# A change to a kernel

A Trainium2 kernel in raw Bass. Each change is traced through the code before it is run; then its result is given, and at the end why.

## The inputs

From the reference program:

~~~python
kernel_name = 'mk_adj_preln_d2_adj_r2_5ba231'
_drawn_inputs = setup_inputs
def setup_inputs(seed: int=0):
    np.random.seed(seed)
    _w = jnp.asarray
    def _rec_inputs():
        import jax
        import jax.numpy as jnp
        _gk = jax.random.key(seed)
        x = -0.0002928 + 1 * jax.random.normal(jax.random.fold_in(_gk, 1), (8, 1024, 256), jnp.float32)
        _a = jax.random.bernoulli(jax.random.fold_in(_gk, 2), 0.00195312, (1024, 1024))
        _a = jnp.logical_or(_a, jnp.swapaxes(_a, -1, -2))
        _a = jnp.logical_or(_a, jnp.eye(1024, dtype=bool))
        adj = _a.astype(jnp.int32)
        return (x, adj)
    x, adj = _rec_inputs()
    def _L0_gnn_setup():
        import jax, jax.numpy as jnp
        import numpy as np
        D_MODEL = 256
        NUM_HEADS = 8
        D_HEAD = D_MODEL // NUM_HEADS
        B, N = (4, 1024)
        key = jax.random.key(seed)
        ks = jax.random.split(key, 10)
        s = 1.0 / np.sqrt(D_MODEL)
        inp = {'h': jax.random.normal(ks[0], (B, N, D_MODEL), dtype=jnp.float32), 'adj': jax.random.randint(ks[1], (N, N), 0, 2, dtype=jnp.int32), 'Wq': jax.random.uniform(ks[2], (D_MODEL, D_MODEL), jnp.float32, -s, s), 'bq': jax.random.uniform(ks[3], (D_MODEL,), jnp.float32, -s, s), 'Wk': jax.random.uniform(ks[4], (D_MODEL, D_MODEL), jnp.float32, -s, s), 'bk': jax.random.uniform(ks[5], (D_MODEL,), jnp.float32, -s, s), 'Wv': jax.random.uniform(ks[6], (D_MODEL, D_MODEL), jnp.float32, -s, s), 'bv': jax.random.uniform(ks[7], (D_MODEL,), jnp.float32, -s, s), 'Wo': jax.random.uniform(ks[8], (D_MODEL, D_MODEL), jnp.float32, -s, s), 'bo': jax.random.uniform(ks[9], (D_MODEL,), jnp.float32, -s, s)}
        return inp
    _L0_gnn_all = _L0_gnn_setup()
    _L0_gnn_in = {k: v for k, v in _L0_gnn_all.items() if k in ('Wq', 'bq', 'Wk', 'bk', 'Wv', 'bv', 'Wo', 'bo')}
    del _L0_gnn_all
    def _L1_gnn_setup():
        import jax, jax.numpy as jnp
        import numpy as np
        B, K, DIN, DOUT = (32, 64, 256, 256)
        key = jax.random.key(seed)
        k1, k2, k3, k4 = jax.random.split(key, 4)
        x = jax.random.normal(k1, (B, K, DIN), dtype=jnp.float32)
        adj = jax.random.randint(k2, (K, K), 0, 2, dtype=jnp.int32)
        W = jax.random.normal(k3, (DOUT, 2 * DIN), dtype=jnp.float32) * 0.02
        b = jax.random.normal(k4, (DOUT,), dtype=jnp.float32) * 0.02
        return {'x': x, 'adj': adj, 'W': W, 'b': b}
    _L1_gnn_all = _L1_gnn_setup()
    _L1_gnn_in = {k: v for k, v in _L1_gnn_all.items() if k in ('W', 'b')}
    del _L1_gnn_all
    return {'x': x, 'adj': adj, 'L0_gnn_Wq': _L0_gnn_in['Wq'], 'L0_gnn_bq': _L0_gnn_in['bq'], 'L0_gnn_Wk': _L0_gnn_in['Wk'], 'L0_gnn_bk': _L0_gnn_in['bk'], 'L0_gnn_Wv': _L0_gnn_in['Wv'], 'L0_gnn_bv': _L0_gnn_in['bv'], 'L0_gnn_Wo': _L0_gnn_in['Wo'], 'L0_gnn_bo': _L0_gnn_in['bo'], 'L1_gnn_W': _L1_gnn_in['W'], 'L1_gnn_b': _L1_gnn_in['b']}
def setup_inputs(seed=0):
    import zlib
    import numpy as np
    out = dict(_drawn_inputs(seed))
    spreads = {}
    factors = {'L0_gnn_Wq': 5.952,
     'L0_gnn_bq': 8.0,
     'L0_gnn_Wk': 5.825,
     'L0_gnn_bk': 8.0,
     'L0_gnn_bv': 2.727}
    for name, (base, spread) in spreads.items():
        noise = np.random.default_rng([zlib.crc32(name.encode()), seed]).standard_normal(out[name].shape)
        drawn = base * np.exp(spread * noise) if base else spread * noise
        out[name] = jnp.asarray(drawn.astype(out[name].dtype))
    for name, factor in factors.items():
        out[name] = (out[name] * factor).astype(out[name].dtype)
    return out
~~~

## The kernel

This version passes the check below. Parts that the changes do not touch are left out, as marked.

~~~python
from contextlib import ExitStack
import concourse.bass as bass
from concourse import mybir
F32 = mybir.dt.float32
F16 = mybir.dt.float16
F8 = mybir.dt.float8e4
BF16 = mybir.dt.bfloat16
I32 = mybir.dt.int32
ALU = mybir.AluOpType
ACT = mybir.ActivationFunctionType
B, N, D = 8, 1024, 256
HEADS, DH = 8, 32
P = 128
NT = N // P
KC = D // P
GH = P // DH
QB = 4
QK_DMAS = 2 * 4
UNITS = HEADS * NT
BLOCKS = UNITS // 8
W_SCALE = 64.0
SCALE = float(DH) ** -0.5
EPS = 1e-5
NEG = -1e30
WQ, WK, WV, WO, WI = 0, D, 2 * D, 3 * D, 4 * D
W_COLS = 6 * D
TERMS = [(0, 0), (0, 1), (1, 0)]
def unit(u):
    return (u // 8) % 2, u // 16, (u // 2) % GH, u % 2
FRONT = ((17, 18, 20, 22), (27, 30, 33, 37), (43, 45, 49, 50), (52, 53, 54, 55))
TAIL = (31, 47, 1, 15)
SUMS = (28, 29, 32, 34, 35, 36, 38, 39)
PV = (10, 11, 12, 13, 14, 15, 15, 16)
FRONT_ALONE = tuple(tuple(8 + 4 * n + i for i in range(4)) for n in range(4))
TAIL_ALONE = (None, None, 1, 5)
SUMS_ALONE = tuple(range(17, 25))
PV_ALONE = (10, 10, 10, 10, 11, 11, 11, 11)
ADJ = (3, 4, 5, 6, 7, 11, 15, 19)
WEIGHTS = 2
ARRIVE, CLEAR = 21, 24
class Plan:
    def __init__(self, prev, own, front, front_steps=FRONT, tail_steps=TAIL, sums=SUMS, last_pv=PV, steps=UNITS):
        self.prev, self.own, self.front = prev, own, front
        self.front_steps, self.tail_steps, self.last_pv, self.steps = front_steps, tail_steps, last_pv, steps
        self.relus, self.split = ((-4, -3), -2) if own else ((-4, -4), -3)
        self.tails = [2, 3] * prev + [0, 1] * own
        fronts = range(4) if front else ()
        self.norms = sorted([("front", n) for n in fronts] + [("tail", m) for m in self.tails], key=self.turn_step)
        pieces = [(self.turn_step(j), "h", j) for j in self.norms]
        for n in fronts:
            pieces += [(at, kind, n) for at, kind in zip(front_steps[n][1:], "qkv")]
        for m in self.tails:
            pieces += [(tail_steps[m], "o", m), (tail_steps[m] + 10, "m", 2 * m), (tail_steps[m] + 11, "m", 2 * m + 1)]
        if prev:
            pieces += [(s, "a", i) for i, s in enumerate(sums)]
        self.pieces = sorted(pieces, key=lambda p: p[0])
        assert len({p[0] for p in pieces}) == len(pieces) and self.pieces[-1][0] < steps - 3
        self.copies = [p[1:] for p in self.pieces if p[1] in "ma"]
    def turn_step(self, job):
        return self.front_steps[job[1]][0] if job[0] == "front" else self.tail_steps[job[1]] + 9
    def fill(self, kind, index):
        return [p[1:] for p in self.pieces].index((kind, index)) + 1
    def messages(self, tile):
        return [p[2] for p in self.pieces if p[1] == "m"].index(tile) + 1
    def piece_at(self, s, kind, offset=0):
        return [p[2] for p in self.pieces if p[0] == s - offset and p[1] == kind]
    def norms_at(self, s, offset):
        return [(i, j) for i, j in enumerate(self.norms) if self.turn_step(j) == s - offset]
    def exists(self, i):
        return self.prev if i < 0 else self.own
    def unit_at(self, s, offset=0):
        return [u for u in (s - offset,) if self.exists(u) and u < UNITS]
    def sums_at(self, s):
        return [k for k in range(-1, BLOCKS) if self.exists(k) and 8 * k + 9 == s]
    def pv_at(self, s, offset=0):
        found = []
        for k in range(-2, BLOCKS):
            tiles = [t for t in range(NT) if 8 * k + (self.last_pv if k == -1 else PV)[t] == s - offset]
            if self.exists(k) and tiles:
                found.append((k, tiles))
        return found
    def blocks_at(self, s, offset):
        return [k for k, tiles in self.pv_at(s, offset) if tiles[-1] == NT - 1]
    def totals(self):
        norms, tails = len(self.norms), len(self.tails)
        out = {"stats": 2 * norms, "moments": 2 * norms, "side": len(self.pieces),
               "x0": 16 * ((norms + 1) // 2), "x1": 16 * (norms // 2)}
        out |= {n: norms for n in ("vareps", "rstd", "negmean", "relu", "hhi", "hlo", "ht")}
        out |= {n: tails for n in ("xbias", "x1done")}
        out |= {n: 2 * tails for n in ("m32", "msghi", "msglo", "self", "scaled", "base")}
        if self.prev:
            out |= {"sum32": NT, "result": NT, "stored": 64}
        if self.own:
            out |= {n: UNITS for n in ("scores", "masked", "exp", "copy0", "copy1")}
            out |= {n: BLOCKS for n in ("pv", "invunit", "inv", "invtp", "invt", "o32", "ohi", "olo")}
            out |= {"tp": 2 * UNITS, "qk1": 16 * QK_DMAS, "vop0": 16, "vop1": 16}
        if self.front:
            out |= {"qk32": 8, "qkhi": 8, "qklo": 8, "v32": 4, "v": 4, "qkept": 64, "kkept": 64, "vkept": 64,
                    "qk0": 16 * QK_DMAS * (1 if self.own else 2)}
        return {n: v for n, v in out.items() if v}
class Round:
    def __init__(self, plan, now, was=None, before=None):
        self.plan, self.now, self.was, self.before = plan, now, was, before
    def known(self, name, n):
        return n > 0 or self.was is not None and name in self.before.totals()
    def count(self, name, n):
        if n > 0:
            return self.now[name], n
        return self.was[name], self.before.totals()[name] + n
    def of(self, i):
        return self.now if i >= 0 else self.was
def buffer(u):
    return 1 if u % UNITS == UNITS - 1 else u % UNITS % 3
def buffer_before(u):
    return {0: -4, 1: -1, 2: -2, UNITS - 1: UNITS - 3}.get(u, u - 3)
def gnn_kernel(nc, x, adj, w_t, b_qk, b_v, b_o, b_msg, ident, qk_dram, v_dram, out):
    with ExitStack() as ctx:
        def sb(name, shape, dt):
            return ctx.enter_context(nc.sbuf_tensor(name, shape, dt))
        def pb(name, shape, dt):
            return ctx.enter_context(nc.psum_tensor(name, shape, dt))
# ... lines 122 to 128 left out
        minus_half = sb("minus_half", [P, 2], F32)
        mask_add = sb("mask_add", [P, NT, N], BF16)
        adj_t = sb("adj_t", [P, NT, N], F8)
        deg = sb("deg", [P, NT], F32)
        q_op = sb("q_op", [P, HEADS, N], F16)
        k_op = sb("k_op", [P, HEADS, N], F16)
        v_op = sb("v_op", [P, KC, NT, P], F32)
        qk16 = sb("qk16", [P, 2, 2, KC, 2 * P], F16)
        v32 = sb("v32", [P, 2, D], F32)
        probs = sb("probs", [P, 3, N], F32)
        probs_t = sb("probs_t", [P, 2, GH, NT, 2 * P], F32)
        neg_max = sb("neg_max", [P, UNITS], F32)
        row_sum = sb("row_sum", [P, UNITS], F32)
        inv_unit = sb("inv_unit", [P, 8], F32)
        inv_sum = sb("inv_sum", [P, 2, GH, DH], F32)
        o32 = sb("o32", [P, 2 * P], F32)
        o16 = sb("o16", [P, 2, KC, N], F16)
        x_in = sb("x_in", [P, 2, 2, D], F32)
        x1 = sb("x1", [P, 2, D], F32)
        stats = sb("stats", [P, 16, 6], F32)
        mean_var = sb("mean_var", [P, 16, 2], F32)
        var_eps = sb("var_eps", [P, 16], F32)
        rstd = sb("rstd", [P, 16], F32)
        neg_mean = sb("neg_mean", [P, 16], F32)
        h32 = sb("h32", [P, 2, D], F32)
        h16 = sb("h16", [P, 2, 2, D], F16)
        h_t = sb("h_t", [P, 2, KC, 2 * P], F16)
        qk32 = sb("qk32", [P, KC, 2 * P], F32)
        msg16 = sb("msg16", [P, NT, 2, D], F16)
        m32 = sb("m32", [P, 2, 2 * D], F32)
        base = sb("base", [P, NT, D], F32)
        adj_raw = probs_t[:, 0, :, :, :].bitcast(I32).rearrange("p h k q -> p (h k q)")\
                                        .rearrange("p (t n) -> p t n", t=NT)
        adj16 = probs_t[:, 1, 0, 0:4, :].bitcast(F16).rearrange("p k q -> p (k q)").rearrange("p (t n) -> p t n", t=2)
        w_raw = probs[:, :, :].rearrange("p a n -> p (a n)").rearrange("p (c n) -> p c n", c=KC)
# ... lines 164 to 168 left out
        def sem(name):
            sems[name] = ctx.enter_context(nc.semaphore(name))
            return sems[name]
# ... lines 172 to 184 left out
        round_sems = (
# ... lines 186 to 212 left out
            "qklo",
            "v32",
            "v",
            "qkept", "kkept",
            "vkept",
            "xbias",
            "x1done",
            "m32",
            "msghi",
            "msglo",
            "self",
            "scaled",
            "base",
            "sum32",
            "result",
            "stored",
            "qk0",
            "qk1",
            "vop0", "vop1",
        )
        sets = [{name: sem(f"s_{name}_{i}") for name in round_sems} for i in range(2)]
        s_arrive = sem("s_arrive")
        go = {e: sem(f"s_go_{e}") for e in ("pe", "act", "dve", "sp")}
        def x1_of(plan, m):
            return x1 if plan.own or m == 2 else v32
        def h_lo(eng, r, order):
            eng.wait_ge(r.now["hhi"], order + 1)
            eng.tensor_tensor(h16[:, 1, :, :], h32[:, :, :], h16[:, 0, :, :],
                              ALU.subtract).then_inc(r.now["hlo"], 1)
        def qk_lo(eng, r, n, which):
            eng.wait_ge(r.now["qkhi"], 2 * n + which + 1)
            eng.tensor_tensor(qk16[:, which, 1, :, :], qk32[:, :, :], qk16[:, which, 0, :, :],
                              ALU.subtract).then_inc(r.now["qklo"], 1)
        def o_lo(eng, r, k):
            at = slice(2 * P * (k % BLOCKS // 2), 2 * P * (k % BLOCKS // 2) + 2 * P)
            eng.wait_ge(*r.count("ohi", k + 1))
            eng.tensor_tensor(o16[:, 1, k % 2, at], o32[:, :], o16[:, 0, k % 2, at],
                              ALU.subtract).then_inc(r.of(k)["olo"], 1)
        def message_lo(eng, r, tile):
            copy = m32[:, r.plan.copies.index(("m", tile)) % 2, :]
            eng.wait_ge(r.now["msghi"], r.plan.messages(tile))
            eng.tensor_tensor(msg16[:, tile, 1, :], copy[:, D:2 * D], msg16[:, tile, 0, :],
                              ALU.subtract).then_inc(r.now["msglo"], 1)
        def own_terms(eng, r, tile):
            i = r.plan.messages(tile)
            copy = m32[:, r.plan.copies.index(("m", tile)) % 2, 0:D]
            eng.wait_ge(r.now["m32"], i)
            eng.tensor_tensor(copy, copy, bias_msg[:, :], ALU.add).then_inc(r.now["self"], 1)
            eng.wait_ge(r.now["self"], i)
            eng.tensor_scalar(copy, copy, deg[:, tile:tile + 1], 1.0 / W_SCALE, ALU.mult,
                              ALU.mult).then_inc(r.now["scaled"], 1)
            eng.wait_ge(r.now["scaled"], i)
            if r.plan.prev and tile == 0:
                eng.wait_ge(r.now["stored"], 64)
            eng.tensor_tensor(base[:, tile, :], copy, x1_of(r.plan, tile // 2)[:, tile % 2, :],
                              ALU.add).then_inc(r.now["base"], 1)
        def side_bank(plan, kind, index):
            return side_ps if plan.own or plan.fill(kind, index) % 2 == 0 else s_ps[:, 1, 512:1024]
        x_t = x.rearrange("b (t p) c -> b p t c", p=P)
        out_t = out.rearrange("b (t p) c -> b p t c", p=P)
        qk_rows = [qk_dram[which].rearrange("a g p n -> p (a g) n") for which in range(2)]
        v_rows = v_dram.rearrange("(t p) c -> p t c", p=P)
        front_only = Plan(prev=False, own=False, front=True, front_steps=FRONT_ALONE, steps=40)
        middle = Plan(prev=True, own=True, front=True)
        last = Plan(prev=True, own=True, front=False)
        SETUP = Round(front_only, sets[1])
        FIRST = Round(Plan(prev=False, own=True, front=True), sets[0], sets[1], front_only)
        MIDDLE = [Round(middle, sets[b], sets[1 - b], middle) for b in range(2)]
        LAST = Round(last, sets[1], sets[0], middle)
        REST = Round(Plan(prev=True, own=False, front=False, tail_steps=TAIL_ALONE, sums=SUMS_ALONE,
                          last_pv=PV_ALONE, steps=40), sets[0], sets[1], last)
        def arrive(eng):
            eng.sem_inc(s_arrive, 1)
        def let_go(eng, name):
            eng.wait_ge(go[name], 1)
            eng.sem_clear(go[name])
        block = ctx.enter_context(nc.Block())
        @block.sync
        def _(sp):
            def load_x(r, i, b):
                kind, n = r.plan.norms[i]
                plan, place = (r.plan, i - 2) if i >= 2 else (r.before, i - 2)
                if plan:
                    before, m = plan.norms[place]
                    if before == "front":
                        sp.wait_ge(*r.count("relu", i - 1))
                    else:
                        done = plan.tails.index(m) + 1 - (0 if i >= 2 else len(plan.tails))
                        sp.wait_ge(*r.count("x1done", done))
                batch = b + 1 if kind == "front" else (b - 1 if n >= 2 else b)
                sp.dma_start(x_in[:, i % 2, :, :],
                             x_t[bass.ds(batch, 1), :, 2 * n:2 * n + 2, :].rearrange("b p t c -> p (b t) c")
                             ).then_inc(r.now[("x0", "x1")[i % 2]], 16)
            def keep_qk(r, n, which):
                if n == 0 and r.plan.own:
                    sp.wait_ge(r.now["qk1"], 16 * QK_DMAS)
                sp.wait_ge(r.now["qklo"], 2 * n + which + 1)
                sp.dma_start(qk_rows[which][:, :, 2 * P * n:2 * P * n + 2 * P],
                             qk16[:, which, :, :, :].rearrange("p a g n -> p (a g) n")
                             ).then_inc(r.now[("qkept", "kkept")[which]], 16)
            def keep_v(r, n):
                if n == 0 and r.plan.own:
                    sp.wait_ge(r.now["vop0"], 16)
                    sp.wait_ge(r.now["vop1"], 16)
                sp.wait_ge(r.now["v"], n + 1)
                sp.dma_start(v_rows[:, 2 * n:2 * n + 2, :], v32[:, :, :]).then_inc(r.now["vkept"], 16)
            def load_qk(r, g, done, nodes=slice(0, N)):
                for rows, (q_part, k_part) in enumerate([(0, 0), (0, 1), (1, 0), (1, 1)]):
                    for which, part, to in ((0, q_part, q_op), (1, k_part, k_op)):
                        sp.dma_start(to[DH * rows:DH * rows + DH, GH * g:GH * g + GH, nodes],
                                     qk_dram[which, part, g].rearrange("(h p) n -> p h n", p=DH)[:, :, nodes]
                                     ).then_inc(done, 16)
            def load_v(r, g):
                sp.wait_ge(*r.count("vkept", 0))
                if r.known("pv", g - 1):
                    sp.wait_ge(*r.count("pv", g - 1))
                sp.dma_start(v_op[:, g, :, :], v_rows[:, :, P * g:P * g + P]).then_inc(r.now[("vop0", "vop1")[g]], 16)
            def store(r, i, b):
                sp.wait_ge(r.now["result"], 2 * i + 2)
                sp.dma_start(out_t[bass.ds(b - 1, 1), :, 2 * i:2 * i + 2, :].rearrange("b p t c -> p (b t) c"),
                             base[:, 2 * i:2 * i + 2, :]).then_inc(r.now["stored"], 16)
            def a_round(r, b):
                for i in range(0 if r is SETUP else 2):
                    load_x(r, i, b)
                if r.plan.own:
                    if r.known("scores", 0):
                        sp.wait_ge(*r.count("scores", 0))
                    load_qk(r, 1, r.now["qk1"])
                for s in range(r.plan.steps):
                    for g in range(KC):
                        if r.plan.own and s == PV[-1] - 16 + 8 * g + 1:
                            load_v(r, g)
                    for i, _ in r.plan.norms_at(s, -2):
                        if i + 2 < len(r.plan.norms):
                            load_x(r, i + 2, b)
                    for n in r.plan.piece_at(s, "q", 2):
                        keep_qk(r, n, 0)
                    for n in r.plan.piece_at(s, "k", 2):
                        keep_qk(r, n, 1)
                    for n in r.plan.piece_at(s, "v", 2):
                        keep_v(r, n)
                    if r is SETUP and s == FRONT_ALONE[1][3] + 2:
                        sp.wait_ge(r.now["qkept"], 32)
                        sp.wait_ge(r.now["kkept"], 32)
                        load_qk(r, 0, r.now["qk0"], slice(0, N // 2))
                    for i in r.plan.piece_at(s, "a", 2):
                        if i % 2:
                            store(r, i // 2, b)
                    if r.was and s == ARRIVE:
                        arrive(sp)
                if r.plan.front:
                    sp.wait_ge(r.now["qkept"], 64)
                    sp.wait_ge(r.now["kkept"], 64)
                    if r.plan.own:
                        sp.wait_ge(r.now["scores"], UNITS - 8)
                    load_qk(r, 0, r.now["qk0"], slice(N // 2 if r is SETUP else 0, N))
                if r.was:
                    let_go(sp, "sp")
# ... lines 371 to 388 left out
        def _(pe):
            def adj_transposes(t):
                pe.wait_ge(s_adj16, t + 1)
                if t >= 2:
                    pe.wait_ge(s_adjt, t - 1)
                bank = t_ps[:, t % 2, :].bitcast(F16)
                for j in range(NT):
                    mm = pe.transpose(bank[:, P * j:P * j + P], adj16[:, t % 2, P * j:P * j + P], ident16[:, :])
                mm.then_inc(s_adjtp, 1)
# ... lines 398 to 411 left out
            def transposes(r, u):
                pe.wait_ge(*r.count("exp", u + 1))
                for half in range(2):
                    if r.known("copy0", u):
                        pe.wait_ge(*r.count(("copy0", "copy1")[half], u))
                    for j in range(4):
                        k = 4 * half + j
                        mm = pe.transpose(t_ps[:, half, P * j:P * j + P], probs[:, buffer(u), P * k:P * k + P],
                                          ident32[:, :])
                    mm.then_inc(r.of(u)["tp"], 1)
# ... lines 422 to 437 left out
            def turn_inverse(r, k):
                pe.wait_ge(*r.count("inv", k + 1))
                for qt in range(2):
                    mm = pe.transpose(o_ps[:, 2 * P + P * qt:2 * P + P * qt + P],
                                      inv_sum[:, qt, :, :].rearrange("p h d -> p (h d)"), ident32[:, :])
                mm.then_inc(r.of(k)["invtp"], 1)
            def bank_read(r, kind, index):
                at = r.plan.fill(kind, index) - (1 if r.plan.own else 2)
                if at < 0:
                    return
                if at == 0:
                    if r.was:
                        pe.wait_ge(*r.count("v32" if r.before.front else "m32", 0))
                    return
                _, before, i = r.plan.pieces[at - 1]
                if before == "h":
                    pe.wait_ge(r.now["ht"], r.plan.norms.index(i) + 1)
                elif before in "qk":
                    pe.wait_ge(r.now["qk32"], 2 * i + (2 if before == "k" else 1))
                elif before == "v":
                    pe.wait_ge(r.now["v32"], i + 1)
                elif before == "o":
                    pe.wait_ge(r.now["x1done"], r.plan.tails.index(i) + 1)
                elif before == "m":
                    pe.wait_ge(r.now["m32"], r.plan.messages(i))
                else:
                    pe.wait_ge(r.now["sum32"], i + 1)
            def turn_h(r, order, job):
                pe.wait_ge(r.now["hhi"], order + 1)
                pe.wait_ge(r.now["hlo"], order + 1)
# ... lines 468 to 475 left out
            def q_or_k(r, n, which):
# ... lines 477 to 480 left out
                if which == 0:
                    pe.wait_ge(r.now["ht"], r.plan.norms.index(("front", n)) + 1)
                bank_read(r, "qk"[which], n)
                for g in range(KC):
# ... lines 485 to 514 left out
            def messages(r, tile):
                bank = side_bank(r.plan, "m", tile)
                if tile % 2 == 0:
                    pe.wait_ge(r.now["ht"], r.plan.norms.index(("tail", tile // 2)) + 1)
                bank_read(r, "m", tile)
                at = P * (tile % 2)
                for i, (h_part, w_part) in enumerate(TERMS):
                    for c in range(KC):
                        mm = pe.matmul(bank[:, :], h_t[:, h_part, c, at:at + P], w16[:, w_part, c, WI:WI + 2 * D],
                                       start=(i + c == 0), stop=(i == 2 and c == KC - 1))
                mm.then_inc(r.now["side"], 1)
# ... lines 526 to 551 left out
            def a_round(r):
                for s in range(r.plan.steps):
                    if r.plan.own:
                        scores(r, s)
                    for u in r.plan.unit_at(s, 2):
                        transposes(r, u)
                    for k, tiles in r.plan.pv_at(s):
                        times_v(r, k, tiles)
                    for k in r.plan.blocks_at(s, 0):
                        turn_inverse(r, k)
                    side(r, s)
                    if r is SETUP and s - 1 in ADJ:
                        adj_transposes(ADJ.index(s - 1))
                    if r.was and s == ARRIVE:
                        arrive(pe)
                if r.was:
                    let_go(pe, "pe")
# ... lines 569 to 577 left out
        def _(act):
            def adj_float(t):
                act.wait_ge(s_adjload[t], 16)
                if t >= 2:
                    act.wait_ge(s_adjtp, t - 1)
                nc.scalar.activation(adj16[:, t % 2, :], adj_raw[:, t, :], ACT.Copy,
                                     accum_out=deg[:, t:t + 1]).then_inc(s_adj16, 1)
            def weight_hi():
                act.wait_ge(s_wload, 16)
                nc.scalar.activation(w16[:, 0, :, :], w_raw, ACT.Copy, scale=W_SCALE).then_inc(s_whi, 1)
            def exponentials(r, u):
                act.wait_ge(r.now["masked"], u + 1)
                at = probs[:, buffer(u), :]
                nc.scalar.activation(at, at, ACT.Exp, bias=neg_max[:, u:u + 1], scale=-1.0,
                                     accum_out=row_sum[:, u:u + 1]).then_inc(r.now["exp"], 1)
            def copy_half(r, u):
                _, _, hh, qt = unit(u % UNITS)
                act.wait_ge(*r.count("tp", 2 * u + 1))
                nc.scalar.copy(probs_t[:, u // 8 % 2, hh, 0:4, P * qt:P * qt + P],
                               t_ps[:, 0, :].rearrange("p (k q) -> p k q", k=4)).then_inc(r.of(u)["copy0"], 1)
            def copy_inverse(r, k):
                act.wait_ge(*r.count("invtp", k + 1))
                if r.known("ohi", k):
                    act.wait_ge(*r.count("ohi", k))
                    act.wait_ge(*r.count("olo", k))
                nc.scalar.copy(o32[:, :], o_ps[:, 2 * P:4 * P]).then_inc(r.of(k)["invt"], 1)
            def relu(r, order, job, t):
                if t == 0:
                    act.wait_ge(r.now["negmean"], order + 1)
                    if r.known("hhi", order):
                        act.wait_ge(*r.count("hhi", order))
                        act.wait_ge(*r.count("hlo", order))
                source = x_in[:, order % 2, :, :] if job[0] == "front" else x1_of(r.plan, job[1])[:, :, :]
                i = 2 * order + t
                op = nc.scalar.activation(h32[:, t, :], source[:, t, :], ACT.Relu, bias=neg_mean[:, i:i + 1],
                                          scale=rstd[:, i:i + 1])
                if t == 1:
                    op.then_inc(r.now["relu"], 1)
            def copy_h_t(r, job):
                act.wait_ge(r.now["side"], r.plan.fill("h", job))
                nc.scalar.copy(h_t[:, :, :, :].rearrange("p a c n -> p (a c n)"),
                               side_bank(r.plan, "h", job)[:, :].bitcast(F16)).then_inc(r.now["ht"], 1)
            def copy_qk(r, n, which):
                bank = side_bank(r.plan, "qk"[which], n)
                act.wait_ge(r.now["side"], r.plan.fill("qk"[which], n))
                if r.known("qkhi", 2 * n + which):
                    act.wait_ge(*r.count("qkhi", 2 * n + which))
                    act.wait_ge(*r.count("qklo", 2 * n + which))
                if r is SETUP and n + which == 0:
                    act.wait_ge(s_biases, 2)
                for g in range(KC):
                    op = nc.scalar.activation(qk32[:, g, :], bank[:, 2 * P * g:2 * P * g + 2 * P],
                                              ACT.Identity, bias=bias_qk[:, which, g:g + 1],
                                              scale=(SCALE if which == 0 else 1.0) / W_SCALE)
                op.then_inc(r.now["qk32"], 1)
            def copy_v(r, n):
                bank = side_bank(r.plan, "v", n)
                act.wait_ge(r.now["side"], r.plan.fill("v", n))
                if r.known("vkept", n):
                    act.wait_ge(*r.count("vkept", 16 * n))
                nc.scalar.activation(v32[:, :, :].rearrange("p t c -> p (t c)"), bank[:, :], ACT.Copy,
                                     scale=1.0 / W_SCALE).then_inc(r.now["v32"], 1)
            def copy_buffer_free(r, use):
                if use < 2:
                    if r.known("base", 0):
                        act.wait_ge(*r.count("base", use - 1))
                        act.wait_ge(*r.count("msglo", use - 1))
                    return
                kind, i = r.plan.copies[use - 2]
                if kind == "m":
                    act.wait_ge(r.now["base"], r.plan.messages(i))
                    act.wait_ge(r.now["msglo"], r.plan.messages(i))
                else:
                    act.wait_ge(r.now["result"], i + 1)
            def copy_messages(r, tile):
                bank = side_bank(r.plan, "m", tile)
                use = r.plan.copies.index(("m", tile))
                act.wait_ge(r.now["side"], r.plan.fill("m", tile))
                copy_buffer_free(r, use)
                nc.scalar.copy(m32[:, use % 2, :], bank[:, :]).then_inc(r.now["m32"], 1)
            def copy_sums(r, i):
                bank = side_bank(r.plan, "a", i)
                use = r.plan.copies.index(("a", i))
                act.wait_ge(r.now["side"], r.plan.fill("a", i))
                copy_buffer_free(r, use)
                nc.scalar.activation(m32[:, use % 2, 0:D], bank[:, 0:D], ACT.Copy,
                                     scale=1.0 / W_SCALE).then_inc(r.now["sum32"], 1)
            def side(r, s):
                for _, job in r.plan.norms_at(s, 0):
# ... lines 667 to 680 left out
            def a_round(r):
                for s in range(r.plan.steps):
                    for u in r.plan.unit_at(s, 2):
                        copy_half(r, u)
                    for k in r.plan.blocks_at(s, 1):
                        copy_inverse(r, k)
                    if r.plan.own:
                        exponentials(r, s)
                    if r is SETUP and s == WEIGHTS:
                        weight_hi()
                    if r is SETUP and s in ADJ:
                        adj_float(ADJ.index(s))
                    side(r, s)
                    if r.was and s == ARRIVE:
                        arrive(act)
                if r.was:
                    let_go(act, "act")
# ... lines 698 to 705 left out
        def _(dve):
            def adj_masks(t):
                dve.wait_ge(s_adjload[t], 16)
                nc.vector.tensor_scalar(mask_add[:, t, :], adj_raw[:, t, :], 0.0, NEG, ALU.is_equal,
                                        ALU.mult).then_inc(s_mask, 1)
                dve.wait_ge(s_adjtp, t + 1)
                nc.vector.tensor_copy(adj_t[:, :, P * t:P * t + P],
                                      t_ps[:, t % 2, :].bitcast(F16).rearrange("p (j q) -> p j q", j=NT),
                                      saturate=False).then_inc(s_adjt, 1)
            def weight_lo():
                dve.wait_ge(s_whi, 1)
                nc.vector.scalar_tensor_tensor(out=w16[:, 1, :, :], in0=w_raw, scalar=W_SCALE, in1=w16[:, 0, :, :],
                                               op0=ALU.mult, op1=ALU.subtract).then_inc(s_wlo, 1)
                dve.wait_ge(s_const, 16 * 4)
                nc.vector.tensor_scalar(bias_qk[:, 0, :], bias_qk[:, 0, :], SCALE, None, ALU.mult).then_inc(s_biases, 1)
                nc.vector.tensor_scalar(bias_msg[:, :], bias_msg[:, :], W_SCALE, None, ALU.mult).then_inc(s_biases, 1)
            def mask_scores(r, u):
                _, qb, _, qt = unit(u)
                dve.wait_ge(r.now["scores"], u + 1)
                before = buffer_before(u)
                if r.known("tp", before + 1):
                    dve.wait_ge(*r.count("tp", 2 * before + 2))
                nc.vector.tensor_tensor_reduce(
                    out=probs[:, buffer(u), :], in0=s_ps[:, u % 2, :], in1=mask_add[:, 2 * qb + qt, :], scale=-1.0,
                    scalar=3e38, op0=ALU.add, op1=ALU.min, accum_out=neg_max[:, u:u + 1]).then_inc(r.now["masked"], 1)
            def copy_half(r, u):
                _, _, hh, qt = unit(u % UNITS)
                dve.wait_ge(*r.count("tp", 2 * u + 2))
                nc.vector.tensor_copy(probs_t[:, u // 8 % 2, hh, 4:8, P * qt:P * qt + P],
                                      t_ps[:, 1, :].rearrange("p (k q) -> p k q", k=4)).then_inc(r.of(u)["copy1"], 1)
            def inverse_sums(r, k):
                dve.wait_ge(*r.count("exp", 8 * k + 8))
                if r.known("inv", k):
                    dve.wait_ge(*r.count("inv", k))
                at = 8 * (k % BLOCKS)
                nc.vector.reciprocal(inv_unit[:, :], row_sum[:, at:at + 8]).then_inc(r.of(k)["invunit"], 1)
            def normalise(r, k):
                at = slice(2 * P * (k % BLOCKS // 2), 2 * P * (k % BLOCKS // 2) + 2 * P)
                dve.wait_ge(*r.count("invt", k + 1))
                nc.vector.tensor_tensor(o32[:, :], o_ps[:, 0:2 * P], o32[:, :], ALU.mult).then_inc(r.of(k)["o32"], 1)
                dve.wait_ge(*r.count("o32", k + 1))
                nc.vector.tensor_copy(o16[:, 0, k % 2, at], o32[:, :]).then_inc(r.of(k)["ohi"], 1)
            def statistics(r, order, job):
                if job[0] == "front":
                    dve.wait_ge(r.now[("x0", "x1")[order % 2]], 16 * (order // 2 + 1))
                source = x_in[:, order % 2, :, :] if job[0] == "front" else x1_of(r.plan, job[1])[:, :, :]
                for t in range(2):
                    i = 2 * order + t
                    nc.vector.bn_stats(stats[:, i, :], source[:, t, :]).then_inc(r.now["stats"], 1)
                for t in range(2):
                    i = 2 * order + t
                    dve.wait_ge(r.now["stats"], i + 1)
                    nc.vector.bn_aggr(mean_var[:, i, :], stats[:, i, :]).then_inc(r.now["moments"], 1)
            def negative_mean(r, order):
                at = slice(2 * order, 2 * order + 2)
                dve.wait_ge(r.now["rstd"], order + 1)
                nc.vector.scalar_tensor_tensor(out=neg_mean[:, at], in0=mean_var[:, at, 0], scalar=-1.0,
                                               in1=rstd[:, at], op0=ALU.mult, op1=ALU.mult).then_inc(r.now["negmean"], 1)
            def h_hi(r, order):
                dve.wait_ge(r.now["relu"], order + 1)
                if r.known("side", order):
                    turned = r.plan.fill("h", r.plan.norms[order - 1]) if order else 0
                    dve.wait_ge(*r.count("side", turned))
                nc.vector.tensor_copy(h16[:, 0, :, :], h32[:, :, :]).then_inc(r.now["hhi"], 1)
            def qk_hi(r, n, which):
                dve.wait_ge(r.now["qk32"], 2 * n + which + 1)
                if r.known("qkept", n):
                    dve.wait_ge(*r.count(("qkept", "kkept")[which], 16 * n))
                nc.vector.tensor_copy(qk16[:, which, 0, :, :], qk32[:, :, :]).then_inc(r.now["qkhi"], 1)
            def first_residual(r, m):
                bank = side_bank(r.plan, "o", m)
                order = r.plan.tails.index(m)
                norm = r.plan.norms.index(("tail", m))
                dve.wait_ge(r.now["side"], r.plan.fill("o", m))
                dve.wait_ge(r.now["xbias"], order + 1)
                if r.known("base", order) and not (order and r is REST):
                    last = r.plan.norms.index(("tail", r.plan.tails[order - 1])) + 1 if order else 0
                    dve.wait_ge(*r.count("relu", last))
                    dve.wait_ge(*r.count("base", 2 * order))
                nc.vector.scalar_tensor_tensor(
                    out=x1_of(r.plan, m)[:, :, :], in0=bank[:, :].rearrange("p (t c) -> p t c", t=2),
                    scalar=1.0 / W_SCALE, in1=x_in[:, norm % 2, :, :], op0=ALU.mult, op1=ALU.add).then_inc(r.now["x1done"], 1)
                dve.wait_ge(r.now["x1done"], order + 1)
            def message_hi(r, tile):
                dve.wait_ge(r.now["m32"], r.plan.messages(tile))
                copy = m32[:, r.plan.copies.index(("m", tile)) % 2, :]
                nc.vector.tensor_copy(msg16[:, tile, 0, :], copy[:, D:2 * D]).then_inc(r.now["msghi"], 1)
            def side(r, s):
                for k in r.plan.blocks_at(s, 1):
                    normalise(r, k)
                    if not r.plan.own:
                        o_lo(dve, r, k)
                for order, job in r.plan.norms_at(s, -7):
                    statistics(r, order, job)
                for order, _ in r.plan.norms_at(s, -5):
                    negative_mean(r, order)
                for order, _ in r.plan.norms_at(s, r.plan.split):
                    h_hi(r, order)
                    if not r.plan.own:
                        h_lo(dve, r, order)
                for n in r.plan.piece_at(s, "q", 1):
                    qk_hi(r, n, 0)
                    if not r.plan.own:
                        qk_lo(dve, r, n, 0)
                for n in r.plan.piece_at(s, "k", 1):
                    qk_hi(r, n, 1)
                    if not r.plan.own:
                        qk_lo(dve, r, n, 1)
                for tile in r.plan.piece_at(s, "m", 1):
                    message_hi(r, tile)
                    if not r.plan.own:
                        message_lo(dve, r, tile)
                        own_terms(dve, r, tile)
                for m in r.plan.piece_at(s, "o"):
                    first_residual(r, m)
            def a_round(r):
                for s in range(r.plan.steps):
                    if r.plan.own:
                        mask_scores(r, s)
                    if r is SETUP and s == WEIGHTS:
                        weight_lo()
                    if r is SETUP and s - 1 in ADJ:
                        adj_masks(ADJ.index(s - 1))
                    for k in r.plan.sums_at(s):
                        inverse_sums(r, k)
                    for u in r.plan.unit_at(s, 2):
                        copy_half(r, u)
                    side(r, s)
                    if r.was and s == ARRIVE:
                        arrive(dve)
                if r.was:
                    let_go(dve, "dve")
# ... lines 838 to 847 left out
        def _(pool):
            def inverse_deviation(r, order):
                at = slice(2 * order, 2 * order + 2)
                pool.wait_ge(r.now["moments"], 2 * order + 2)
                nc.gpsimd.tensor_scalar(var_eps[:, at], mean_var[:, at, 1], 1.0, EPS, ALU.mult,
                                        ALU.add).then_inc(r.now["vareps"], 1)
                pool.wait_ge(r.now["vareps"], order + 1)
                nc.gpsimd.tensor_tensor(rstd[:, at], var_eps[:, at], minus_half[:, :], ALU.pow).then_inc(r.now["rstd"], 1)
            def repeat_inverse(r, k):
                pool.wait_ge(*r.count("invunit", k + 1))
                if r.known("invtp", k):
                    pool.wait_ge(*r.count("invtp", k))
                units = inv_unit[:, :].rearrange("p (h q) -> p q h", q=2)
                nc.gpsimd.tensor_copy(inv_sum[:, :, :, :],
                                      units[:, :, :, None].to_broadcast([P, 2, GH, DH])).then_inc(r.of(k)["inv"], 1)
            def v_bias(r, n):
                pool.wait_ge(r.now["v32"], n + 1)
                if r is SETUP and n == 0:
                    pool.wait_ge(s_const, 16 * 4)
                for t in range(2):
                    op = nc.gpsimd.tensor_tensor(v32[:, t, :], v32[:, t, :], bias_v[:, :], ALU.add)
                op.then_inc(r.now["v"], 1)
            def x_bias(r, m):
                norm = r.plan.norms.index(("tail", m))
                pool.wait_ge(r.now[("x0", "x1")[norm % 2]], 16 * (norm // 2 + 1))
                for t in range(2):
                    op = nc.gpsimd.tensor_tensor(x_in[:, norm % 2, t, :], x_in[:, norm % 2, t, :], bias_o[:, :],
                                                 ALU.add)
                op.then_inc(r.now["xbias"], 1)
            def result(r, i):
                pool.wait_ge(r.now["sum32"], i + 1)
                if i == 0:
                    pool.wait_ge(r.now["base"], r.plan.messages(NT - 1))
                nc.gpsimd.tensor_tensor(base[:, i, :], base[:, i, :], m32[:, r.plan.copies.index(("a", i)) % 2, 0:D],
                                        ALU.add).then_inc(r.now["result"], 1)
            def side(r, s):
                if r.plan.own:
                    for k in r.plan.blocks_at(s, 1):
                        o_lo(pool, r, k)
                for m in r.plan.piece_at(s, "o", -1):
                    x_bias(r, m)
                for order, _ in r.plan.norms_at(s, -7):
                    inverse_deviation(r, order)
                if r.plan.own:
                    for order, _ in r.plan.norms_at(s, r.plan.split):
                        h_lo(pool, r, order)
                    for n in r.plan.piece_at(s, "q", 1):
                        qk_lo(pool, r, n, 0)
                for n in r.plan.piece_at(s, "v", 1):
                    v_bias(r, n)
                if r.plan.own:
# ... lines 899 to 903 left out
                for i in r.plan.piece_at(s, "a", 1):
                    result(r, i)
            def clear(semaphores, reached):
                pool.wait_ge(s_arrive, 4)
                for name, value in reached.items():
                    pool.wait_ge(semaphores[name], value)
                for name in reached:
                    pool.sem_clear(semaphores[name])
                pool.sem_clear(s_arrive)
                for s in go.values():
                    pool.sem_inc(s, 1)
            def a_round(r):
                for s in range(r.plan.steps):
                    side(r, s)
                    for k in r.plan.sums_at(s):
                        repeat_inverse(r, k)
                    if r.was and s == CLEAR:
                        clear(r.was, r.before.totals())
            def make_up(r, plan):
                for name, value in plan.totals().items():
                    short = r.plan.totals().get(name, 0)
                    if value > short:
                        if short:
                            pool.wait_ge(r.now[name], short)
                        pool.sem_inc(r.now[name], value - short)
# ... lines 929 to 938 left out
            for name, value in REST.plan.totals().items():
                pool.wait_ge(REST.now[name], value)
def kernel(x, adj, L0_gnn_Wq, L0_gnn_bq, L0_gnn_Wk, L0_gnn_bk, L0_gnn_Wv, L0_gnn_bv, L0_gnn_Wo, L0_gnn_bo,
           L1_gnn_W, L1_gnn_b):
# ... lines 943 to 945 left out
    W = np.asarray(L1_gnn_W)
# ... lines 947 to 956 left out
    args = [nc.dram_tensor(n, a.shape, mybir.dt.from_np(a.dtype), kind="ExternalInput").ap()
            for n, a in arrays.items()]
    qk_dram = nc.dram_tensor("qk_next", (2, 2, KC, P, N), F16, kind="Internal").ap()
    v_dram = nc.dram_tensor("v_next", (N, D), F32, kind="Internal").ap()
    result = nc.dram_tensor("out", (B, N, D), F32, kind="ExternalOutput").ap()
# ... lines 962 to 965 left out
~~~

## The check

Each version is built for the chip and then run in the instruction-level simulator with its race detector on. The run must end, and the outputs must be finite and agree with the reference within bounds. A version can fail by a data race, a semaphore race, a deadlock, NaN or inf, wrong values, a read of memory that it has not written, or a refusal by the build. The simulator fills memory that was never written with NaN and refuses most reads of bytes that still belong to an earlier tile.

## Change 1, to the kernel above

~~~diff
--- before.py
+++ after.py
@@ -27,12 +27,12 @@
 TERMS = [(0, 0), (0, 1), (1, 0)]
 def unit(u):
     return (u // 8) % 2, u // 16, (u // 2) % GH, u % 2
-FRONT = ((17, 18, 20, 22), (27, 30, 33, 37), (43, 45, 49, 50), (52, 53, 54, 55))
-TAIL = (31, 47, 1, 15)
-SUMS = (28, 29, 32, 34, 35, 36, 38, 39)
-PV = (10, 11, 12, 13, 14, 15, 15, 16)
+FRONT = ((7, 8, 9, 11), (17, 19, 20, 21), (39, 40, 41, 43), (49, 51, 52, 53))
+TAIL = ((37, 44, 45, 47), (48, 56, 57, 60), (1, 12, 13, 15), (16, 23, 24, 25))
+SUMS = (27, 28, 29, 31, 32, 33, 35, 36)
+PV = (10, 10, 10, 10, 14, 14, 14, 14)
 FRONT_ALONE = tuple(tuple(8 + 4 * n + i for i in range(4)) for n in range(4))
-TAIL_ALONE = (None, None, 1, 5)
+TAIL_ALONE = (None, None, (1, 10, 11, 12), (5, 14, 15, 16))
 SUMS_ALONE = tuple(range(17, 25))
 PV_ALONE = (10, 10, 10, 10, 11, 11, 11, 11)
 ADJ = (3, 4, 5, 6, 7, 11, 15, 19)
@@ -50,14 +50,16 @@
         for n in fronts:
             pieces += [(at, kind, n) for at, kind in zip(front_steps[n][1:], "qkv")]
         for m in self.tails:
-            pieces += [(tail_steps[m], "o", m), (tail_steps[m] + 10, "m", 2 * m), (tail_steps[m] + 11, "m", 2 * m + 1)]
+            o, _, first, second = tail_steps[m]
+            pieces += [(o, "o", m), (first, "m", 2 * m), (second, "m", 2 * m + 1)]
         if prev:
             pieces += [(s, "a", i) for i, s in enumerate(sums)]
         self.pieces = sorted(pieces, key=lambda p: p[0])
         assert len({p[0] for p in pieces}) == len(pieces) and self.pieces[-1][0] < steps - 3
+        assert not own or not any(8 * k + at == p[0] for p in pieces for k in range(-2, BLOCKS) for at in PV)
         self.copies = [p[1:] for p in self.pieces if p[1] in "ma"]
     def turn_step(self, job):
-        return self.front_steps[job[1]][0] if job[0] == "front" else self.tail_steps[job[1]] + 9
+        return self.front_steps[job[1]][0] if job[0] == "front" else self.tail_steps[job[1]][1]
     def fill(self, kind, index):
         return [p[1:] for p in self.pieces].index((kind, index)) + 1
     def messages(self, tile):
@@ -144,7 +146,7 @@
         o32 = sb("o32", [P, 2 * P], F32)
         o16 = sb("o16", [P, 2, KC, N], F16)
         x_in = sb("x_in", [P, 2, 2, D], F32)
-        x1 = sb("x1", [P, 2, D], F32)
+        x1 = sb("x1", [P, 2, 2, D], F32)
         stats = sb("stats", [P, 16, 6], F32)
         mean_var = sb("mean_var", [P, 16, 2], F32)
         var_eps = sb("var_eps", [P, 16], F32)
@@ -234,7 +236,7 @@
         s_arrive = sem("s_arrive")
         go = {e: sem(f"s_go_{e}") for e in ("pe", "act", "dve", "sp")}
         def x1_of(plan, m):
-            return x1 if plan.own or m == 2 else v32
+            return x1[:, plan.tails.index(m) % 2, :, :]
         def h_lo(eng, r, order):
             eng.wait_ge(r.now["hhi"], order + 1)
             eng.tensor_tensor(h16[:, 1, :, :], h32[:, :, :], h16[:, 0, :, :],
@@ -340,7 +342,7 @@
                     load_qk(r, 1, r.now["qk1"])
                 for s in range(r.plan.steps):
                     for g in range(KC):
-                        if r.plan.own and s == PV[-1] - 16 + 8 * g + 1:
+                        if r.plan.own and s == max(0, PV[-1] - 15 + 8 * g):
                             load_v(r, g)
                     for i, _ in r.plan.norms_at(s, -2):
                         if i + 2 < len(r.plan.norms):
@@ -778,10 +780,8 @@
                 norm = r.plan.norms.index(("tail", m))
                 dve.wait_ge(r.now["side"], r.plan.fill("o", m))
                 dve.wait_ge(r.now["xbias"], order + 1)
-                if r.known("base", order) and not (order and r is REST):
-                    last = r.plan.norms.index(("tail", r.plan.tails[order - 1])) + 1 if order else 0
-                    dve.wait_ge(*r.count("relu", last))
-                    dve.wait_ge(*r.count("base", 2 * order))
+                if r.known("base", order - 1):
+                    dve.wait_ge(*r.count("base", 2 * (order - 1)))
                 nc.vector.scalar_tensor_tensor(
                     out=x1_of(r.plan, m)[:, :, :], in0=bank[:, :].rearrange("p (t c) -> p t c", t=2),
                     scalar=1.0 / W_SCALE, in1=x_in[:, norm % 2, :, :], op0=ALU.mult, op1=ALU.add).then_inc(r.now["x1done"], 1)
@@ -795,7 +795,7 @@
                     normalise(r, k)
                     if not r.plan.own:
                         o_lo(dve, r, k)
-                for order, job in r.plan.norms_at(s, -7):
+                for order, job in r.plan.norms_at(s, -6):
                     statistics(r, order, job)
                 for order, _ in r.plan.norms_at(s, -5):
                     negative_mean(r, order)
@@ -886,7 +886,7 @@
                         o_lo(pool, r, k)
                 for m in r.plan.piece_at(s, "o", -1):
                     x_bias(r, m)
-                for order, _ in r.plan.norms_at(s, -7):
+                for order, _ in r.plan.norms_at(s, -6):
                     inverse_deviation(r, order)
                 if r.plan.own:
                     for order, _ in r.plan.norms_at(s, r.plan.split):
~~~

### Trace

1. The diff, in order.
 - Constants: FRONT, TAIL (now 4-tuples), SUMS, PV and TAIL_ALONE move pieces, turns and the probability-times-V steps.
 - Plan: tail pieces and turns come from the tuples, and an assert keeps pieces off PV steps.
 - `x1` grows from `[P, 2, D]` to `[P, 2, 2, D]`. `x1_of` picks a half by `tails.index(m) % 2` and drops `v32`.
 - `load_v` moves to `max(0, PV[-1] - 15 + 8 * g)`.
 - `first_residual` swaps its relu and base waits for base 2*(order-1).
 - `statistics` and `inverse_deviation` move from -7 to -6.

2. Do the asserts of `Plan` hold? The middle round's steps are 1, 7, 8, 9, 11, 12, 13, 15, 16, 17, 19, 20, 21, 23, 24, 25, 27, 28, 29, 31, 32, 33, 35, 36, 37, 39, 40, 41, 43, 44, 45, 47, 48, 49, 51, 52, 53, 56, 57, 60. That is 40 distinct values, and 60 < 61. PV steps are 2 or 6 modulo 8, and no piece has either residue. REST keeps 1, 5, 10 to 12, 14 to 24. `(None, None, ...)` is never unpacked there, since its tails are 2 and 3. The asserts pass.

3. PV: block k runs tiles 0-3 at 8k+10 and 4-7 at 8k+14. Unit 8k+7 is transposed and copied at 8k+9, before both. Block 6 ends at 62 and is normalised at 63, inside its own round; k = -2 would fall at -6 and -2, so nothing runs twice. Block 7 ends at step 6 of the next round. `repeat_inverse` for block 0 at step 9 waits for the old `invtp` total, reached at 6. `times_v` is left out; its groups of four match PV_ALONE.

4. Does each tail follow its blocks? Tail 0 at 37 needs block 1 (normalised at 23). Tail 1 at 48 needs block 3 (39). Tail 2 at 1 needs block 5 (55 of the round before). Tail 3 at 16 needs block 7 (7). In REST, block 7 is normalised at 4 and tail 3 comes at 5. All hold.

5. `load_v`: g=0 at step 0 waits for pv 8-1 = 7, which is block 6, the last user of `v_op[:, 0]`. g=1 at step 7 waits for pv 8, given at step 6. `keep_v(0)` at 13 waits for both vop loads. FIRST has no earlier pv, so `known` skips the wait. No cycle appears.

6. x loads. Middle norms by turn: front0 7, tail2 12, front1 17, tail3 23, front2 39, tail0 44, front3 49, tail1 56. Norm 1 loads at the start, and `x_bias` at step 0 waits for x1 at 16. Norm 3 loads at 10, after x1done 1, and is used at 15. Norm 5 loads at 21 and is used at 36. Norm 7 loads at 42 and is used at 47. In FIRST, tail0 is norm 3, loaded at 15, and tail1 is norm 5, loaded at 42. In LAST, norms 0 and 1 load at the start, 2 at 10, 3 at 21. Parities agree across rounds.

7. Are the statistics moved before the data exist? Tails run them at 6, 17, 38 and 50, after residuals at 1, 16, 37 and 48. REST has 4 and 8 after 1 and 5. The negative mean at turn-5 waits for `rstd`, and the relu at turn-4 waits for `negmean`. This closes.

8. `x1` reuse. Middle tails [2, 3, 0, 1] take halves 0, 1, 0, 1. Order 0 waits for old base 8-2 = 6, which covers tail 0, the former user of half 0. Order 1 waits for 8, order 2 for 2, order 3 for 4. After FIRST, `make_up` waits for base 4 and adds 4, so 6 is met only afterwards. REST waits for 6 and 8. The removed relu wait is implied: `own_terms` waits for `m32`, behind the messages matmul, behind `ht`, behind `hhi`, and `h_hi` waits for `relu`.

9. Could a wait on the old set come after ARRIVE at 21 or the clear at 24? `first_residual` order 1 is at 16, `copy_buffer_free` uses 0 and 1 are at pieces 13 and 15, `qk_hi` n=0 at 9 and 10, `copy_v` n=0 at piece 11, `h_hi` order 0 at 5 (10 in LAST). All come earlier. Unseen waits are not judged.

10. Side bank and `h_t`. Each h is followed by its q, k, v or m before the next h. The first fill at step 1 follows `transposes(-1)`, which waits for exp 64, queued on the Scalar engine after the last message copy. Messages 0 to 3 start at 45, after the sums end at 36; base tile 0 waits for stored 64.

11. Space: `x1` adds 2048 bytes per partition. The tensors of the seven lines left out are named by their uses: ident32 512, ident16 256, w16 2*2*1536*2 = 12288, bias_qk 16, bias_v, bias_o and bias_msg 1024 each (width D, taken as fp32). These make 16144, and `minus_half` brings 16152.

12. Adding on: mask_add 16384 (32536), adj_t 8192 (40728), deg 32 (40760), q_op and k_op 32768 (73528), v_op 8192 (81720), qk16 4096 (85816), v32 2048 (87864), probs 12288 (100152), probs_t 65536 (165688), neg_max, row_sum and inv_unit 544 (166232), inv_sum and o32 2048 (168280), o16 8192 (176472), x_in 4096 (180568), x1 4096 (184664), stats to neg_mean 704 (185368), h32, h16 and h_t 6144 (191512), qk32 2048 (193560), msg16 8192 (201752), m32 4096 (205848), base 8192 (214040).

13. The Trainium skill's SBUF page gives 224 KiB active less 16 KiB of DMA-descriptor scratch, about 208 KiB usable, which is 212992 bytes. The old total, 211992, fits with 1000 bytes to spare. The new total is 1048 bytes over. The old `x1_of` borrowed `v32` for tail 3 in REST, which fits a kernel short of just such a 2 KiB buffer.

14. Could the sum be too high? Every entry has a printed shape except the seven, and their widths follow from their operands. Only narrower biases or an unreserved scratch area would save it; the bias tensors are added to fp32 data and nothing printed narrows them.

15. Schedule, waits and buffer reuse all close on the printed lines. The one fault is the allocation of `x1` at 4096 bytes, met at build time before any instruction runs. The forecast is a refusal for lack of SBUF, with some doubt about the exact limit and the unprinted tensors.

Verdict before the run: the build refuses it (chance of passing: 25 in 100).

### Result

The version was refused by the build.

~~~text
AssertionError: ran out of SBUF while allocating tensor base (dt.float32[128, 8, 256]); need 8192B, have 6944B (base=222400, top=229344)
  line 962, in kernel: gnn_kernel(nc, *args, qk_dram, v_dram, result)
  line 161, in gnn_kernel: base = sb("base", [P, NT, D], F32)
  line 121, in sb: return ctx.enter_context(nc.sbuf_tensor(name, shape, dt))
~~~

## Trying a fix

Step 13 found this overflow. `base` needs 8192 bytes with 6944 left, 1248 short, after `x1` gained 2048. The tails' lifetimes permit one `x1` with its old reuse waits and `v32` in REST; the new steps and offsets stay.

~~~diff
--- before.py
+++ after.py
@@ -147,5 +147,5 @@
         o16 = sb("o16", [P, 2, KC, N], F16)
         x_in = sb("x_in", [P, 2, 2, D], F32)
-        x1 = sb("x1", [P, 2, 2, D], F32)
+        x1 = sb("x1", [P, 2, D], F32)
         stats = sb("stats", [P, 16, 6], F32)
         mean_var = sb("mean_var", [P, 16, 2], F32)
@@ -237,5 +237,5 @@
         go = {e: sem(f"s_go_{e}") for e in ("pe", "act", "dve", "sp")}
         def x1_of(plan, m):
-            return x1[:, plan.tails.index(m) % 2, :, :]
+            return x1 if plan.own or m == 2 else v32
         def h_lo(eng, r, order):
             eng.wait_ge(r.now["hhi"], order + 1)
@@ -781,6 +781,8 @@
                 dve.wait_ge(r.now["side"], r.plan.fill("o", m))
                 dve.wait_ge(r.now["xbias"], order + 1)
-                if r.known("base", order - 1):
-                    dve.wait_ge(*r.count("base", 2 * (order - 1)))
+                if r.known("base", order) and not (order and r is REST):
+                    last = r.plan.norms.index(("tail", r.plan.tails[order - 1])) + 1 if order else 0
+                    dve.wait_ge(*r.count("relu", last))
+                    dve.wait_ge(*r.count("base", 2 * order))
                 nc.vector.scalar_tensor_tensor(
                     out=x1_of(r.plan, m)[:, :, :], in0=bank[:, :].rearrange("p (t c) -> p t c", t=2),
~~~

Freeing 2048 bytes covers the 1248 missing and leaves 800. The new risk is a stall at steps 16 and 48, where the residual waits for `base` of messages filled at 15 and 47. `message_hi` precedes it on that engine, and likely the left-out Pool lines run `own_terms` at offset 1, before the next statistics are needed. A fault in the rescheduled steps, hidden by the refusal, remains possible. Chance of passing: 80 in 100.

The patched version passed the check.

The run confirms that one 2048-byte `x1` lets the kernel build and that the moved steps pass with it; it was not run on a chip. The patch cures the shortage and keeps the new schedule, but gives up the two halves of `x1`: where an earlier tail used the same buffer, the residual waits again for that tail's `base`, while REST's second tail takes `v32` and skips the wait. The restored relu wait is already implied, by step 8's chain. The forecast's placing of `own_terms` is a guess at left-out lines.

## Why change 1 failed

The rule is the allocator's: tensors live together must fit under its top, whatever their reuse waits allow. The Trainium skill's SBUF page gives the size behind it. Before the change `x1` had one half, guarded by the waits for the previous tail's relu and `base`, and REST borrowed `v32` for its second tail. That borrowing gave REST a second buffer with no further allocation. The change gave `x1` a second half of its own in every round, and `base`, allocated last, no longer fitted.

On a chip. The build refuses this version, so no program exists and nothing reaches a chip.

The trace in hindsight. The forecast was right. Steps 11 to 13 decided it, by adding the tensors in bytes up to `base`.

Step 13 is false in two numbers: "fits with 1000 bytes to spare" is 800 (6944 + 2048 - 8192), and "1048 bytes over" is 1248 (8192 - 6944). The sum before `base`, 205848, plus 16384 of scratch is 222232. The message has 222400, 168 more, and its top is 32 below 229376; together these give the missing 200.

Step 11 took seven tensors' shapes from their uses, a guess that landed within those 168 bytes. The refusal settles the doubts of steps 14 and 15 about the limit and the unprinted tensors. The patched version ran the moved steps and passed, which agrees with steps 2 to 7. The two halves of step 8, with their shorter waits, were not run.

To carry over. When a change enlarges an SBUF tensor in a nearly full kernel, add every live tensor in bytes per partition, scratch included, and compare the growth with the bytes left after the last allocation. Here 2048 bytes of growth met a margin of 800.
